# A change to a kernel

A Trainium2 kernel in raw Bass. Each change is traced through the code before it is run; then its result is given, and at the end why.

## The inputs

The reference program's inputs, by name, type and shape:

~~~text
x: float32 [4, 256, 256]
itok_BxS_13_99985: int32 [4, 256]
ctx_2048: float32 [4, 256, 256]
L0_ffn_gate_w: float32 [8, 256]
L0_ffn_w1: float32 [8, 176, 256]
L0_ffn_w2: float32 [8, 256, 176]
L0_ffn_w3: float32 [8, 176, 256]
L0_ffn_sw1: float32 [352, 256]
L0_ffn_sw2: float32 [256, 352]
L0_ffn_sw3: float32 [352, 256]
~~~

## The kernel

This version passes the check below.

~~~python
from contextlib import ExitStack
import concourse.bass as bass
from concourse import mybir
P = 128
T, D = 1024, 256
KD = D // P
HALVES = 2
TH = T // HALVES
TT = TH // P
EA = 4
FA = 256
IDS_PER_EXPERT = 12500 // EA
EB, IB = 8, 176
SHARED = 2 * IB
SHARED_TILES = -(-SHARED // P)
ROUTED_TILES = EB * IB // P
TILES_B = SHARED_TILES + ROUTED_TILES
WCOLS = 2 * KD * P + D
EPS = 1e-5
E_FLOAT = 2.718281828459045
TILES_A = EA * FA // P
STEPS_A = HALVES * TILES_A
STEPS_B = HALVES * TILES_B
STEPS = STEPS_A + STEPS_B
LAG_A = 2
RAW = 4
TOP = 2
AT_LN1_STATS, AT_LN1_NORM, AT_LN1_TURN = 0, 2, 4
AT_LN2A_STATS, AT_LN2A_NORM, AT_LN2A_TURN, AT_GATE_A, AT_ROUTE_A = 9, 10, 12, 13, 14
B0 = STEPS_A
AT_DENSE_A = B0 + 1
AT_LN2B_STATS, AT_LN2B_NORM, AT_LN2B_TURN, AT_GATE_B, AT_ROUTE_B = B0 + 1, B0 + 2, B0 + 5, B0 + 7, B0 + 8
AT_DENSE_B = B0 + 11
AT_OUT_A = B0 + TILES_B + 1
F32 = mybir.dt.float32
F32R = mybir.dt.float32r
I32 = mybir.dt.int32
U32 = mybir.dt.uint32
ALU = mybir.AluOpType
ACT = mybir.ActivationFunctionType
AX_X = mybir.AxisListType.X
def build(nc, x, tok, ctx_t, gate_t, w_b, consts, sel, out):
    x_tiles = x.rearrange("(t p) d -> p t d", p=P)
    out_tiles = out.rearrange("(t p) d -> p t d", p=P)
    with ExitStack() as ctx:
        def sb(name, shape, dt=F32):
            return ctx.enter_context(nc.sbuf_tensor(name, shape, dt))
        def bank(name):
            return ctx.enter_context(nc.psum_tensor(name, [P, 512], F32))
        def sem(name):
            return ctx.enter_context(nc.semaphore(name))
        xt = sb("xt", [P, HALVES * TT, D])
        ids = sb("ids", [P, T])
        cst = sb("cst", [P, P + TT * EB])
        ident = cst[:, 0:P]
        iota = cst[:, P:P + TT * EB].rearrange("p (t e) -> p t e", t=TT)
        sel_r = sb("sel_r", [P, ROUTED_TILES * P], F32R)
        c_raw = sb("c_raw", [P, EA, KD * D])
        c_hi = sb("c_hi", [P, EA, KD * D], F32R)
        c_lo = sb("c_lo", [P, EA, KD * D], F32R)
        w_raw = sb("w_raw", [P, RAW, WCOLS])
        w_hi = sb("w_hi", [P, TILES_B, WCOLS], F32R)
        w_lo = sb("w_lo", [P, TILES_B, WCOLS], F32R)
        sel_raw = w_raw[:, 0:2, :].rearrange("p a n -> p (a n)")[:, 0:ROUTED_TILES * P]
        g_raw = sb("g_raw", [P, KD, EB])
        g_hl = sb("g_hl", [P, KD, 2 * EB], F32R)
        stat = sb("stat", [P, TT, 6])
        mv = sb("mv", [P, TT, 2])
        var_eps = sb("var_eps", [P, TT])
        rstd = sb("rstd", [P, TT])
        power = sb("power", [P, TT])
        base_e = sb("base_e", [P, TT, EB])
        hn = sb("hn", [P, TT, D])
        ht_hi = [sb(f"ht_hi{s}", [P, KD, T], F32R) for s in range(2)]
        ht_lo = [sb(f"ht_lo{s}", [P, KD, T], F32R) for s in range(2)]
        tm = sb("tm", [P, 2, TH])
        sg = sb("sg", [P, 2, TH])
        hb = sb("hb", [P, 2, TH])
        ids_raw = hb[:, :, :].rearrange("p a n -> p (a n)").bitcast(I32)
        h_hi = [sb(f"h_hi{s}", [P, TH], F32R) for s in range(3)]
        h_lo = [sb(f"h_lo{s}", [P, TH], F32R) for s in range(3)]
        logit = sb("logit", [P, TT, EB])
        lmax = sb("lmax", [P, TT])
        lsub = sb("lsub", [P, TT, EB])
        lexp = sb("lexp", [P, TT, EB])
        lsum = sb("lsum", [P, TT])
        lrec = sb("lrec", [P, TT])
        score = sb("score", [P, TT, EB])
        top_w = sb("top_w", [P, TT, 8])
        top_i = sb("top_i", [P, TT, 8], U32)
        top_if = sb("top_if", [P, TT, TOP])
        hit = sb("hit", [P, TOP, TT, EB])
        part = sb("part", [P, TOP, TT, EB])
        dense = sb("dense", [P, TT, EB])
        dense_hl = sb("dense_hl", [P, TT, P])
        dense_r = sb("dense_r", [P, TT, EB], F32R)
        dense_t = [sb(f"dense_t{h}", [P, TH], F32R) for h in range(HALVES)]
        work = [bank(f"work{b}") for b in range(4)]
        acc = [bank(f"acc{b}") for b in range(4)]
        x_in = [sem(f"x_in{h}") for h in range(HALVES)]
        ids_in, cst_in, sel_in, g_in = sem("ids_in"), sem("cst_in"), sem("sel_in"), sem("g_in")
        c_in = [sem(f"c_in{e}") for e in range(EA)]
        w_in = [sem(f"w_in{s}") for s in range(RAW)]
        out_done = sem("out_done")
        fills = sem("fills")
        resid = sem("resid")
        stats, moments, vars_ready = sem("stats"), sem("moments"), sem("vars_ready")
        rstds, normed = sem("rstds"), sem("normed")
        turned = sem("turned")
        ht_his, ht_los = sem("ht_his"), sem("ht_los")
        ids_step, ids_ready = sem("ids_step"), sem("ids_ready")
        c_his, c_los, w_his, w_los = sem("c_his"), sem("c_los"), sem("w_his"), sem("w_los")
        sel_ready, g_his, g_los = sem("sel_ready"), sem("g_his"), sem("g_los")
        up_a = sem("up_a")
        up_b = sem("up_b")
        spread = sem("spread")
        masked = sem("masked")
        weighted = sem("weighted")
        silus, hiddens = sem("silus"), sem("hiddens")
        hid_his, hid_los = sem("hid_his"), sem("hid_los")
        downs = sem("downs")
        gated = sem("gated")
        route = sem("route")
        shifted, exps = sem("shifted"), sem("exps")
        dense_ready, dense_turned, dense_copied = sem("dense_ready"), sem("dense_turned"), sem("dense_copied")
        summed = sem("summed")
        block = ctx.enter_context(nc.Block())
        def half_a(n):
            return n // TILES_A
        def half_b(n):
            return (n - B0) // TILES_B
        def tile_b(n):
            return (n - B0) % TILES_B
        def routed(n):
            return n >= B0 and tile_b(n) >= SHARED_TILES
        def routed_before(n):
            return sum(routed(m) for m in range(B0, n))
        def f32(ap):
            return ap.bitcast(F32)
        @block.sync
        def _(sp):
            sp.dma_start(xt[:, 0:TT, :], x_tiles[:, 0:TT, :]).then_inc(x_in[0], 16)
            sp.dma_start(c_raw[:, 0, :], ctx_t[0]).then_inc(c_in[0], 16)
            sp.dma_start(xt[:, TT:2 * TT, :], x_tiles[:, TT:2 * TT, :]).then_inc(x_in[1], 16)
            for e in range(1, EA):
                sp.dma_start(c_raw[:, e, :], ctx_t[e]).then_inc(c_in[e], 16)
            sp.dma_start(sel_raw, sel).then_inc(sel_in, 16)
            for g in range(TILES_B):
                if g == 0:
                    sp.wait_ge(sel_ready, 1)
                if g >= RAW:
                    sp.wait_ge(w_los, g - RAW + 1)
                sp.dma_start(w_raw[:, g % RAW, :], w_b[g]).then_inc(w_in[g % RAW], 16)
            for h in range(HALVES):
                for b in range(2):
                    sp.wait_ge(summed, 2 * h + b + 1)
                    sp.dma_start(out_tiles[:, TT * h + 2 * b:TT * h + 2 * b + 2, :],
                                 xt[:, TT * h + 2 * b:TT * h + 2 * b + 2, :]).then_inc(out_done, 16)
            sp.wait_ge(out_done, 16 * 2 * HALVES)
        @block.gpsimd
        def _(pool):
            pool.memset(power[:, :], -0.5).then_inc(fills, 1)
            pool.memset(base_e[:, :, :], E_FLOAT).then_inc(fills, 1)
            pool.memset(dense_hl[:, :, :], 0.0).then_inc(fills, 1)
            pool.wait_ge(fills, 3)
            def rsqrt(n):
                pool.wait_ge(vars_ready, n + 1)
                if n >= 1:
                    pool.wait_ge(normed, TT * n)
                pool.tensor_tensor(rstd[:, :], var_eps[:, :], power[:, :], ALU.pow).then_inc(rstds, 1)
            def exponent(h):
                pool.wait_ge(shifted, h + 1)
                pool.tensor_tensor(lexp[:, :, :], base_e[:, :, :], lsub[:, :, :], ALU.pow).then_inc(exps, 1)
            rsqrt(0)
            for e in range(EA):
                pool.wait_ge(c_his, e + 1)
                pool.tensor_tensor(c_lo[:, e, :], c_raw[:, e, :], f32(c_hi[:, e, :]),
                                   ALU.subtract).then_inc(c_los, 1)
            rsqrt(1)
            for g in range(TILES_B):
                pool.wait_ge(w_his, g + 1)
                pool.tensor_tensor(w_lo[:, g, :], w_raw[:, g % RAW, :], f32(w_hi[:, g, :]),
                                   ALU.subtract).then_inc(w_los, 1)
                if g == AT_LN2A_STATS - 1:
                    rsqrt(2)
            exponent(0)
            rsqrt(3)
            exponent(1)
        @block.scalar
        def _(act):
            act.dma_start(cst[:, :], consts).then_inc(cst_in, 16)
            act.dma_start(ids_raw, tok.partition_broadcast(P)).then_inc(ids_in, 16)
            act.dma_start(g_raw[:, :, :], gate_t).then_inc(g_in, 16)
            nc.scalar.preload_act_table(ACT.Silu)
            def ctx_hi(e):
                act.wait_ge(c_in[e], 16)
                act.activation(c_hi[:, e, :], c_raw[:, e, :], ACT.Copy).then_inc(c_his, 1)
            def turn_hi(n, k, src):
                s, h = n // 2, n % 2
                act.wait_ge(turned, KD * n + k + 1)
                act.activation(ht_hi[s][:, k, TH * h:TH * h + TH], src[:, :], ACT.Copy).then_inc(ht_his, 1)
            def dense_copy(h):
                act.wait_ge(dense_turned, h + 1)
                act.activation(dense_t[h][:, :], work[3][:, :], ACT.Copy).then_inc(dense_copied, 1)
            ctx_hi(0)
            for k in range(KD):
                turn_hi(0, k, work[2 + k])
            for e in range(1, EA):
                ctx_hi(e)
            act.wait_ge(sel_in, 16)
            act.activation(sel_r[:, :], sel_raw, ACT.Copy).then_inc(sel_ready, 1)
            for n in range(STEPS):
                if n < B0:
                    act.wait_ge(masked, n + 1)
                    src = tm[:, n % 2, :]
                else:
                    act.wait_ge(up_a, n + 1)
                    src = work[0][:, :]
                if n >= 2:
                    act.wait_ge(hiddens, n - 1)
                act.activation(sg[:, n % 2, :], src, ACT.Silu).then_inc(silus, 1)
                act.wait_ge(hiddens, n + 1)
                if n >= 3:
                    act.wait_ge(downs, n - 2)
                act.activation(h_hi[n % 3][:, :], hb[:, n % 2, :], ACT.Copy).then_inc(hid_his, 1)
                if 1 <= n <= TILES_B:
                    g = n - 1
                    act.wait_ge(w_in[g % RAW], 16 * (g // RAW + 1))
                    act.activation(w_hi[:, g, :], w_raw[:, g % RAW, :], ACT.Copy).then_inc(w_his, 1)
                if n == AT_LN1_TURN:
                    for k in range(KD):
                        turn_hi(1, k, work[2 + k])
                if n == AT_LN2A_TURN:
                    for k in range(KD):
                        turn_hi(2, k, work[2 + k])
                for k in range(KD):
                    if n == AT_LN2B_TURN + k:
                        turn_hi(3, k, work[3])
                if n == AT_DENSE_A:
                    dense_copy(0)
                if n == AT_DENSE_B:
                    dense_copy(1)
        @block.vector
        def _(dve):
            def norm_stats(n):
                h = n % 2
                if n < 2:
                    dve.wait_ge(x_in[h], 16)
                else:
                    dve.wait_ge(downs, TILES_A * (h + 1))
                    for b in range(2):
                        rows = xt[:, TT * h + 2 * b:TT * h + 2 * b + 2, :].rearrange("p t d -> p (t d)")
                        dve.tensor_tensor(rows, acc[2 * h + b][:, :], rows, ALU.add).then_inc(resid, 1)
                    dve.wait_ge(resid, 2 * (h + 1))
                for t in range(TT):
                    dve.bn_stats(stat[:, t, :], xt[:, TT * h + t, :]).then_inc(stats, 1)
                for t in range(TT):
                    dve.wait_ge(stats, TT * n + t + 1)
                    dve.bn_aggr(mv[:, t, :], stat[:, t, :]).then_inc(moments, 1)
                dve.wait_ge(moments, TT * (n + 1))
                dve.tensor_scalar(var_eps[:, :], mv[:, :, 1], EPS, None, ALU.add).then_inc(vars_ready, 1)
            def norm_apply(n):
                h = n % 2
                dve.wait_ge(rstds, n + 1)
                if n >= 1:
                    dve.wait_ge(turned, KD * n)
                for t in range(TT):
                    dve.tensor_scalar(hn[:, t, :], xt[:, TT * h + t, :], mv[:, t, 0:1], rstd[:, t:t + 1],
                                      ALU.subtract, ALU.mult).then_inc(normed, 1)
            def turn_lo(n, k, src):
                s, h = n // 2, n % 2
                dve.wait_ge(ht_his, KD * n + k + 1)
                dve.tensor_tensor(ht_lo[s][:, k, TH * h:TH * h + TH], src[:, :],
                                  f32(ht_hi[s][:, k, TH * h:TH * h + TH]), ALU.subtract).then_inc(ht_los, 1)
            def expert_ids(h):
                cols = slice(TH * h, TH * h + TH)
                if h == 0:
                    dve.wait_ge(ids_in, 16)
                dve.tensor_scalar(ids[:, cols], ids_raw[:, cols], float(IDS_PER_EXPERT), None,
                                  ALU.is_ge).then_inc(ids_step, 1)
                for e in range(2, EA):
                    dve.wait_ge(ids_step, (EA - 1) * h + e - 1)
                    dve.scalar_tensor_tensor(out=ids[:, cols], in0=ids_raw[:, cols],
                                             scalar=float(e * IDS_PER_EXPERT), in1=ids[:, cols],
                                             op0=ALU.is_ge, op1=ALU.add).then_inc(ids_step, 1)
            LINKS = 15
            def link(h, i, ins):
                ins.then_inc(route, 1)
                dve.wait_ge(route, LINKS * h + i + 1)
            def bc(ap):
                return ap.unsqueeze(2).broadcast_to([P, TT, EB])
            def route_logits(h):
                dve.wait_ge(gated, h + 1)
                if h >= 1:
                    dve.wait_ge(exps, h)
                link(h, 0, dve.tensor_reduce(
                    logit[:, :, :], work[3][:, 0:TT * 2 * EB].rearrange("p (t s e) -> p t e s", t=TT, s=2),
                    AX_X, ALU.add))
                link(h, 1, dve.tensor_reduce(lmax[:, :], logit[:, :, :], AX_X, ALU.max))
                dve.tensor_tensor(lsub[:, :, :], logit[:, :, :], bc(lmax[:, :]),
                                  ALU.subtract).then_inc(shifted, 1)
            def route_weights(h):
                dve.wait_ge(exps, h + 1)
                link(h, 2, dve.tensor_reduce(lsum[:, :], lexp[:, :, :], AX_X, ALU.add))
                link(h, 3, dve.reciprocal(lrec[:, :], lsum[:, :]))
                link(h, 4, dve.tensor_tensor(score[:, :, :], lexp[:, :, :], bc(lrec[:, :]), ALU.mult))
                for t in range(TT):
                    ins = dve.max(top_w[:, t, :], score[:, t, :])
                link(h, 5, ins)
                for t in range(TT):
                    ins = dve.max_index(top_i[:, t, :], top_w[:, t, :], score[:, t, :])
                link(h, 6, ins)
                link(h, 7, dve.tensor_copy(top_if[:, :, :], top_i[:, :, 0:TOP]))
                for r in range(TOP):
                    ins = dve.tensor_tensor(hit[:, r, :, :], iota, bc(top_if[:, :, r]), ALU.is_equal)
                link(h, 8, ins)
                for r in range(TOP):
                    ins = dve.tensor_tensor(part[:, r, :, :], hit[:, r, :, :], bc(top_w[:, :, r]), ALU.mult)
                link(h, 9, ins)
                link(h, 10, dve.tensor_tensor(dense[:, :, :], part[:, 0, :, :], part[:, 1, :, :], ALU.add))
                link(h, 11, dve.tensor_copy(dense_r[:, :, :], dense[:, :, :]))
                if h == 0:
                    dve.wait_ge(fills, 3)
                else:
                    dve.wait_ge(dense_turned, h)
                dve.tensor_copy(dense_hl[:, :, 0:EB], f32(dense_r[:, :, :])).then_inc(dense_ready, 1)
                dve.tensor_tensor(dense_hl[:, :, EB:2 * EB], dense[:, :, :], f32(dense_r[:, :, :]),
                                  ALU.subtract).then_inc(dense_ready, 1)
                dve.wait_ge(dense_ready, 2 * (h + 1))
                dve.sem_inc(route, LINKS - 12)
            def hidden_lo(n):
                dve.wait_ge(hid_his, n + 1)
                if n >= 3:
                    dve.wait_ge(downs, n - 2)
                dve.tensor_tensor(h_lo[n % 3][:, :], hb[:, n % 2, :], f32(h_hi[n % 3][:, :]),
                                  ALU.subtract).then_inc(hid_los, 1)
            def output(h):
                dve.wait_ge(downs, B0 + TILES_B * (h + 1))
                for b in range(2):
                    rows = xt[:, TT * h + 2 * b:TT * h + 2 * b + 2, :].rearrange("p t d -> p (t d)")
                    dve.tensor_tensor(rows, acc[2 * h + b][:, :], rows, ALU.add).then_inc(summed, 1)
            norm_stats(0)
            expert_ids(0)
            norm_apply(0)
            for k in range(KD):
                turn_lo(0, k, work[2 + k])
            for n in range(STEPS):
                h_in = hb[:, n % 2, :]
                if n < B0:
                    h, e = half_a(n), n % TILES_A // (FA // P)
                    dve.wait_ge(up_a, n + 1)
                    if n == 0:
                        dve.wait_ge(ids_step, EA - 1)
                    if n == 1:
                        dve.wait_ge(ids_step, 2 * (EA - 1))
                    if n >= 2:
                        dve.wait_ge(silus, n - 1)
                        dve.wait_ge(hiddens, n - 1)
                    dve.scalar_tensor_tensor(out=tm[:, n % 2, :], in0=ids[:, TH * h:TH * h + TH],
                                             scalar=float(e), in1=work[n % 2][:, :], op0=ALU.is_equal,
                                             op1=ALU.mult).then_inc(masked, 1)
                    if n >= 1:
                        hidden_lo(n - 1)
                    dve.wait_ge(silus, n + 1)
                    if n >= 2:
                        dve.wait_ge(hid_los, n - 1)
                    dve.tensor_tensor(h_in, sg[:, n % 2, :], tm[:, n % 2, :], ALU.mult).then_inc(hiddens, 1)
                else:
                    hidden_lo(n - 1)
                    gate = sg[:, n % 2, :]
                    dve.wait_ge(silus, n + 1)
                    if routed(n):
                        dve.wait_ge(spread, routed_before(n) + 1)
                        dve.tensor_tensor(tm[:, n % 2, :], work[2][:, :], gate, ALU.mult).then_inc(weighted, 1)
                        dve.wait_ge(weighted, routed_before(n) + 1)
                        gate = tm[:, n % 2, :]
                    dve.wait_ge(up_b, n - B0 + 1)
                    dve.wait_ge(hid_los, n - 1)
                    dve.tensor_tensor(h_in, work[1][:, :], gate, ALU.mult).then_inc(hiddens, 1)
                if n == AT_LN1_STATS:
                    norm_stats(1)
                    expert_ids(1)
                if n == AT_LN1_NORM:
                    norm_apply(1)
                    dve.wait_ge(g_in, 16)
                    dve.tensor_copy(g_hl[:, :, 0:EB], g_raw[:, :, :]).then_inc(g_his, 1)
                    dve.wait_ge(g_his, 1)
                    dve.tensor_tensor(g_hl[:, :, EB:2 * EB], g_raw[:, :, :], f32(g_hl[:, :, 0:EB]),
                                      ALU.subtract).then_inc(g_los, 1)
                if n == AT_LN1_TURN:
                    for k in range(KD):
                        turn_lo(1, k, work[2 + k])
                if n == AT_LN2A_STATS:
                    norm_stats(2)
                if n == AT_LN2A_NORM:
                    norm_apply(2)
                if n == AT_LN2A_TURN:
                    for k in range(KD):
                        turn_lo(2, k, work[2 + k])
                if n == AT_GATE_A:
                    dve.wait_ge(cst_in, 16)
                    route_logits(0)
                if n == AT_ROUTE_A:
                    route_weights(0)
                if n == AT_LN2B_STATS:
                    norm_stats(3)
                if n == AT_LN2B_NORM:
                    norm_apply(3)
                for k in range(KD):
                    if n == AT_LN2B_TURN + k:
                        turn_lo(3, k, work[3])
                if n == AT_GATE_B:
                    route_logits(1)
                if n == AT_ROUTE_B:
                    route_weights(1)
                if n == AT_OUT_A:
                    output(0)
            hidden_lo(STEPS - 1)
            output(1)
        @block.tensor
        def _(pe):
            def turn(n, k, dst):
                pe.wait_ge(normed, TT * (n + 1))
                if n >= 1:
                    pe.wait_ge(ht_los, KD * n - KD + k + 1)
                for t in range(TT):
                    mm = pe.transpose(dst[:, P * t:P * t + P], hn[:, t, P * k:P * k + P], ident)
                mm.then_inc(turned, 1)
            def up_passes(dst, hi, lo, s, h):
                cols = slice(TH * h, TH * h + TH)
                for k in range(KD):
                    for w, v in ((hi, ht_hi[s]), (hi, ht_lo[s]), (lo, ht_hi[s])):
                        mm = pe.matmul(dst[:, :], w(k), v[:, k, cols], start=(k == 0 and w is hi and v is ht_hi[s]),
                                       stop=(k == KD - 1 and w is lo))
                return mm
            def up(n):
                if n < B0:
                    h, e, f = half_a(n), n % TILES_A // (FA // P), n % (FA // P)
                    pe.wait_ge(c_los, e + 1)
                    pe.wait_ge(ht_los, KD * (h + 1))
                    if n >= 2:
                        pe.wait_ge(masked, n - 1)
                    up_passes(work[n % 2], lambda k: c_hi[:, e, D * k + P * f:D * k + P * f + P],
                              lambda k: c_lo[:, e, D * k + P * f:D * k + P * f + P], 0, h).then_inc(up_a, 1)
                    return
                h, g = half_b(n), tile_b(n)
                if routed(n):
                    r = routed_before(n)
                    if r == 0:
                        pe.wait_ge(sel_ready, 1)
                    pe.wait_ge(dense_copied, h + 1)
                    if r >= 1:
                        pe.wait_ge(weighted, r)
                    j = g - SHARED_TILES
                    pe.matmul(work[2][:, :], sel_r[:, P * j:P * j + P], dense_t[h][:, :],
                              start=True, stop=True).then_inc(spread, 1)
                pe.wait_ge(w_los, g + 1)
                pe.wait_ge(ht_los, KD * (2 + h + 1))
                if n == B0:
                    pe.wait_ge(masked, STEPS_A)
                else:
                    pe.wait_ge(silus, n)
                up_passes(work[0], lambda k: w_hi[:, g, P * k:P * k + P],
                          lambda k: w_lo[:, g, P * k:P * k + P], 1, h).then_inc(up_a, 1)
                if n > B0:
                    pe.wait_ge(hiddens, n)
                up_passes(work[1], lambda k: w_hi[:, g, P * (KD + k):P * (KD + k) + P],
                          lambda k: w_lo[:, g, P * (KD + k):P * (KD + k) + P], 1, h).then_inc(up_b, 1)
            def down(n):
                if n < B0:
                    h, first, last = half_a(n), n % TILES_A == 0, n % TILES_A == TILES_A - 1
                    e, f = n % TILES_A // (FA // P), n % (FA // P)
                    hi, lo = c_hi[:, e, D * f:D * f + D], c_lo[:, e, D * f:D * f + D]
                else:
                    h, g = half_b(n), tile_b(n)
                    first, last = g == 0, g == TILES_B - 1
                    hi, lo = w_hi[:, g, WCOLS - D:WCOLS], w_lo[:, g, WCOLS - D:WCOLS]
                    if first:
                        pe.wait_ge(resid, 2 * (h + 1))
                pe.wait_ge(hid_los, n + 1)
                for t in range(TT):
                    rows, cols = slice(P * t, P * t + P), slice(D * (t % 2), D * (t % 2) + D)
                    for i, (v, w) in enumerate(((h_hi, hi), (h_hi, lo), (h_lo, hi))):
                        mm = pe.matmul(acc[2 * h + t // 2][:, cols], v[n % 3][:, rows], w,
                                       start=(first and i == 0 and t % 2 == 0), stop=(last and i == 2),
                                       skip_group_check=True)
                mm.then_inc(downs, 1)
            def gate(h):
                pe.wait_ge(g_los, 1)
                pe.wait_ge(ht_los, KD * (2 + h + 1))
                for t in range(TT):
                    rows = slice(TH * h + P * t, TH * h + P * t + P)
                    for k in range(KD):
                        for v in (ht_hi[1], ht_lo[1]):
                            mm = pe.matmul(work[3][:, 2 * EB * t:2 * EB * t + 2 * EB], v[:, k, rows], g_hl[:, k, :],
                                           start=(k == 0 and v is ht_hi[1]), stop=(k == KD - 1 and v is ht_lo[1]))
                mm.then_inc(gated, 1)
            def dense_turn(h):
                pe.wait_ge(dense_ready, 2 * (h + 1))
                for t in range(TT):
                    mm = pe.transpose(work[3][:, P * t:P * t + P], dense_hl[:, t, :], ident)
                mm.then_inc(dense_turned, 1)
            pe.wait_ge(cst_in, 16)
            for k in range(KD):
                turn(0, k, work[2 + k])
            for n in range(STEPS):
                up(n)
                if n == AT_LN1_TURN:
                    for k in range(KD):
                        turn(1, k, work[2 + k])
                if n == AT_LN2A_TURN:
                    for k in range(KD):
                        turn(2, k, work[2 + k])
                if n == AT_GATE_A:
                    gate(0)
                if n == AT_DENSE_A:
                    dense_turn(0)
                for k in range(KD):
                    if n == AT_LN2B_TURN + k:
                        if k == 0:
                            pe.wait_ge(dense_copied, 1)
                        else:
                            pe.wait_ge(ht_los, KD * 3 + k)
                        turn(3, k, work[3])
                if n == AT_GATE_B:
                    gate(1)
                if n == AT_DENSE_B:
                    dense_turn(1)
                if n < B0:
                    if n >= LAG_A:
                        down(n - LAG_A)
                else:
                    if n == B0:
                        down(n - LAG_A)
                    down(n - 1)
            down(STEPS - 1)
def kernel(**inputs):
    import numpy as np
    import concourse.bacc as bacc
    from concourse.bass_utils import run_bass_kernel_spmd as run
    x = np.asarray(inputs["x"])
    tok = np.ascontiguousarray(np.asarray(inputs["itok_BxS_13_99985"]).reshape(T))
    c = np.asarray(inputs["ctx_2048"])
    ctx_t = np.ascontiguousarray(c.transpose(0, 2, 1).reshape(EA, KD, P, D).transpose(0, 2, 1, 3).reshape(EA, P, KD * D))
    def hidden_rows(shared, experts):
        s = np.zeros((SHARED_TILES * P, D), shared.dtype)
        s[:SHARED] = shared
        return np.concatenate([s, experts.reshape(EB * IB, D)]).reshape(TILES_B, P, D)
    def width_major(rows):
        return rows.transpose(0, 2, 1).reshape(TILES_B, KD, P, P).transpose(0, 2, 1, 3).reshape(TILES_B, P, KD * P)
    a = {k: np.asarray(inputs["L0_ffn_" + k]) for k in ("gate_w", "w1", "w2", "w3", "sw1", "sw2", "sw3")}
    w_b = np.ascontiguousarray(np.concatenate([
        width_major(hidden_rows(a["sw1"], a["w1"])), width_major(hidden_rows(a["sw3"], a["w3"])),
        hidden_rows(a["sw2"].T, a["w2"].transpose(0, 2, 1))], axis=2))
    gate_t = np.ascontiguousarray(a["gate_w"].T.reshape(KD, P, EB).transpose(1, 0, 2))
    consts = np.concatenate([np.eye(P, dtype=np.float32),
                             np.tile(np.arange(EB, dtype=np.float32), (P, TT))], axis=1)
    owner = np.arange(EB * IB) // IB
    sel = np.zeros((P, EB * IB), np.float32)
    sel[:2 * EB] = np.tile(owner == np.arange(EB)[:, None], (2, 1))
    nc = bacc.Bacc("TRN2", target_bir_lowering=False, num_devices=1)
    arrays, args = {}, []
    for name, v in (("x", np.ascontiguousarray(x.reshape(T, D))), ("tok", tok), ("ctx_t", ctx_t),
                    ("gate_t", gate_t), ("w_b", w_b), ("consts", consts), ("sel", sel)):
        arrays[name] = v
        args.append(nc.dram_tensor(name, v.shape, mybir.dt.from_np(v.dtype), kind="ExternalInput").ap())
    args.append(nc.dram_tensor("out", (T, D), F32, kind="ExternalOutput").ap())
    build(nc, *args)
    r = run(nc, [arrays], core_ids=[0])
    return r.results[0]["out"].reshape(x.shape)
~~~

## The check

Each version is built for the chip and then run in the instruction-level simulator with its race detector on. The run must end, and the outputs must be finite and agree with the reference within bounds. A version can fail by a data race, a semaphore race, a deadlock, NaN or inf, wrong values, a read of memory that it has not written, or a refusal by the build. The simulator fills memory that was never written with NaN and refuses most reads of bytes that still belong to an earlier tile.

## Change 1, to the kernel above

~~~diff
--- before.py
+++ after.py
@@ -25,13 +25,14 @@
 LAG_A = 2
 RAW = 4
 TOP = 2
-AT_LN1_STATS, AT_LN1_NORM, AT_LN1_TURN = 0, 2, 4
-AT_LN2A_STATS, AT_LN2A_NORM, AT_LN2A_TURN, AT_GATE_A, AT_ROUTE_A = 9, 10, 12, 13, 14
 B0 = STEPS_A
-AT_DENSE_A = B0 + 1
-AT_LN2B_STATS, AT_LN2B_NORM, AT_LN2B_TURN, AT_GATE_B, AT_ROUTE_B = B0 + 1, B0 + 2, B0 + 5, B0 + 7, B0 + 8
-AT_DENSE_B = B0 + 11
-AT_OUT_A = B0 + TILES_B + 1
+LN1B = dict(stats=0, apply=3, turn=5, copy=6)
+LN2A = dict(stats=9, apply=11, turn=12, copy=13)
+LN2B = dict(stats=B0 + 2, apply=B0 + 4, turn=B0 + 6, copy=B0 + 6)
+ROUTE = [dict(gate=14, logits=14, weights=B0, turn=B0 + 1),
+         dict(gate=B0 + 8, logits=B0 + 9, weights=B0 + 11, turn=B0 + 12)]
+OUT_A = B0 + TILES_B + 1
+W_LO_IN_A = 8
 F32 = mybir.dt.float32
 F32R = mybir.dt.float32r
 I32 = mybir.dt.int32
@@ -97,7 +98,7 @@
         dense_t = [sb(f"dense_t{h}", [P, TH], F32R) for h in range(HALVES)]
         work = [bank(f"work{b}") for b in range(4)]
         acc = [bank(f"acc{b}") for b in range(4)]
-        x_in = [sem(f"x_in{h}") for h in range(HALVES)]
+        x_in = [sem(f"x_in{i}") for i in range(2 * HALVES)]
         ids_in, cst_in, sel_in, g_in = sem("ids_in"), sem("cst_in"), sem("sel_in"), sem("g_in")
         c_in = [sem(f"c_in{e}") for e in range(EA)]
         w_in = [sem(f"w_in{s}") for s in range(RAW)]
@@ -117,13 +118,15 @@
         masked = sem("masked")
         weighted = sem("weighted")
         silus, hiddens = sem("silus"), sem("hiddens")
-        hid_his, hid_los = sem("hid_his"), sem("hid_los")
+        hid_his = sem("hid_his")
+        hid_los_a, hid_los_b = sem("hid_los_a"), sem("hid_los_b")
         downs = sem("downs")
         gated = sem("gated")
         route = sem("route")
         shifted, exps = sem("shifted"), sem("exps")
         dense_ready, dense_turned, dense_copied = sem("dense_ready"), sem("dense_turned"), sem("dense_copied")
-        summed = sem("summed")
+        first_pairs = sem("first_pairs")
+        results = sem("results")
         block = ctx.enter_context(nc.Block())
         def half_a(n):
             return n // TILES_A
@@ -135,13 +138,20 @@
             return n >= B0 and tile_b(n) >= SHARED_TILES
         def routed_before(n):
             return sum(routed(m) for m in range(B0, n))
+        def hidden_split(eng, n):
+            if n < B0:
+                eng.wait_ge(hid_los_a, n + 1)
+            else:
+                eng.wait_ge(hid_los_b, n - B0 + 1)
         def f32(ap):
             return ap.bitcast(F32)
         @block.sync
         def _(sp):
-            sp.dma_start(xt[:, 0:TT, :], x_tiles[:, 0:TT, :]).then_inc(x_in[0], 16)
+            for i in range(2):
+                sp.dma_start(xt[:, 2 * i:2 * i + 2, :], x_tiles[:, 2 * i:2 * i + 2, :]).then_inc(x_in[i], 16)
             sp.dma_start(c_raw[:, 0, :], ctx_t[0]).then_inc(c_in[0], 16)
-            sp.dma_start(xt[:, TT:2 * TT, :], x_tiles[:, TT:2 * TT, :]).then_inc(x_in[1], 16)
+            for i in range(2, 4):
+                sp.dma_start(xt[:, 2 * i:2 * i + 2, :], x_tiles[:, 2 * i:2 * i + 2, :]).then_inc(x_in[i], 16)
             for e in range(1, EA):
                 sp.dma_start(c_raw[:, e, :], ctx_t[e]).then_inc(c_in[e], 16)
             sp.dma_start(sel_raw, sel).then_inc(sel_in, 16)
@@ -153,7 +163,7 @@
                 sp.dma_start(w_raw[:, g % RAW, :], w_b[g]).then_inc(w_in[g % RAW], 16)
             for h in range(HALVES):
                 for b in range(2):
-                    sp.wait_ge(summed, 2 * h + b + 1)
+                    sp.wait_ge(results, 2 * h + b + 1)
                     sp.dma_start(out_tiles[:, TT * h + 2 * b:TT * h + 2 * b + 2, :],
                                  xt[:, TT * h + 2 * b:TT * h + 2 * b + 2, :]).then_inc(out_done, 16)
             sp.wait_ge(out_done, 16 * 2 * HALVES)
@@ -171,25 +181,40 @@
             def exponent(h):
                 pool.wait_ge(shifted, h + 1)
                 pool.tensor_tensor(lexp[:, :, :], base_e[:, :, :], lsub[:, :, :], ALU.pow).then_inc(exps, 1)
+            def weights_lo(g):
+                pool.wait_ge(w_his, g + 1)
+                pool.tensor_tensor(w_lo[:, g, :], w_raw[:, g % RAW, :], f32(w_hi[:, g, :]),
+                                   ALU.subtract).then_inc(w_los, 1)
             rsqrt(0)
             for e in range(EA):
                 pool.wait_ge(c_his, e + 1)
                 pool.tensor_tensor(c_lo[:, e, :], c_raw[:, e, :], f32(c_hi[:, e, :]),
                                    ALU.subtract).then_inc(c_los, 1)
-            rsqrt(1)
-            for g in range(TILES_B):
-                pool.wait_ge(w_his, g + 1)
-                pool.tensor_tensor(w_lo[:, g, :], w_raw[:, g % RAW, :], f32(w_hi[:, g, :]),
-                                   ALU.subtract).then_inc(w_los, 1)
-                if g == AT_LN2A_STATS - 1:
+            for n in range(STEPS_A):
+                pool.wait_ge(hid_his, n + 1)
+                if n >= 3:
+                    pool.wait_ge(downs, n - 2)
+                pool.tensor_tensor(h_lo[n % 3][:, :], hb[:, n % 2, :], f32(h_hi[n % 3][:, :]),
+                                   ALU.subtract).then_inc(hid_los_a, 1)
+                if n == LN1B["stats"]:
+                    rsqrt(1)
+                if n == LN2A["stats"]:
                     rsqrt(2)
-            exponent(0)
+                if n % 2 == 1 and n // 2 < W_LO_IN_A:
+                    weights_lo(n // 2)
+                if n == ROUTE[0]["logits"]:
+                    exponent(0)
+            rest = list(range(W_LO_IN_A, TILES_B))
+            weights_lo(rest[0])
+            weights_lo(rest[1])
             rsqrt(3)
+            for g in rest[2:]:
+                weights_lo(g)
             exponent(1)
         @block.scalar
         def _(act):
+            act.dma_start(ids_raw, tok.partition_broadcast(P)).then_inc(ids_in, 16)
             act.dma_start(cst[:, :], consts).then_inc(cst_in, 16)
-            act.dma_start(ids_raw, tok.partition_broadcast(P)).then_inc(ids_in, 16)
             act.dma_start(g_raw[:, :, :], gate_t).then_inc(g_in, 16)
             nc.scalar.preload_act_table(ACT.Silu)
             def ctx_hi(e):
@@ -202,6 +227,7 @@
             def dense_copy(h):
                 act.wait_ge(dense_turned, h + 1)
                 act.activation(dense_t[h][:, :], work[3][:, :], ACT.Copy).then_inc(dense_copied, 1)
+            split_at = [2 * g for g in range(W_LO_IN_A)] + [B0 + g for g in range(TILES_B - W_LO_IN_A)]
             ctx_hi(0)
             for k in range(KD):
                 turn_hi(0, k, work[2 + k])
@@ -219,52 +245,51 @@
                 if n >= 2:
                     act.wait_ge(hiddens, n - 1)
                 act.activation(sg[:, n % 2, :], src, ACT.Silu).then_inc(silus, 1)
+                if n == LN1B["copy"]:
+                    for k in range(KD):
+                        turn_hi(1, k, work[2 + k])
+                if n == LN2A["copy"]:
+                    for k in range(KD):
+                        turn_hi(2, k, work[2 + k])
                 act.wait_ge(hiddens, n + 1)
                 if n >= 3:
                     act.wait_ge(downs, n - 2)
                 act.activation(h_hi[n % 3][:, :], hb[:, n % 2, :], ACT.Copy).then_inc(hid_his, 1)
-                if 1 <= n <= TILES_B:
-                    g = n - 1
+                if n in split_at:
+                    g = split_at.index(n)
                     act.wait_ge(w_in[g % RAW], 16 * (g // RAW + 1))
                     act.activation(w_hi[:, g, :], w_raw[:, g % RAW, :], ACT.Copy).then_inc(w_his, 1)
-                if n == AT_LN1_TURN:
-                    for k in range(KD):
-                        turn_hi(1, k, work[2 + k])
-                if n == AT_LN2A_TURN:
-                    for k in range(KD):
-                        turn_hi(2, k, work[2 + k])
                 for k in range(KD):
-                    if n == AT_LN2B_TURN + k:
+                    if n == LN2B["copy"] + k:
                         turn_hi(3, k, work[3])
-                if n == AT_DENSE_A:
-                    dense_copy(0)
-                if n == AT_DENSE_B:
-                    dense_copy(1)
+                for h in range(HALVES):
+                    if n == ROUTE[h]["turn"]:
+                        dense_copy(h)
         @block.vector
         def _(dve):
-            def norm_stats(n):
+            def norm_stats(n, b):
                 h = n % 2
                 if n < 2:
-                    dve.wait_ge(x_in[h], 16)
+                    dve.wait_ge(x_in[2 * h + b], 16)
                 else:
                     dve.wait_ge(downs, TILES_A * (h + 1))
-                    for b in range(2):
-                        rows = xt[:, TT * h + 2 * b:TT * h + 2 * b + 2, :].rearrange("p t d -> p (t d)")
-                        dve.tensor_tensor(rows, acc[2 * h + b][:, :], rows, ALU.add).then_inc(resid, 1)
-                    dve.wait_ge(resid, 2 * (h + 1))
-                for t in range(TT):
+                    rows = xt[:, TT * h + 2 * b:TT * h + 2 * b + 2, :].rearrange("p t d -> p (t d)")
+                    dve.tensor_tensor(rows, acc[2 * h + b][:, :], rows, ALU.add).then_inc(resid, 1)
+                    dve.wait_ge(resid, 2 * h + b + 1)
+                for t in range(2 * b, 2 * b + 2):
                     dve.bn_stats(stat[:, t, :], xt[:, TT * h + t, :]).then_inc(stats, 1)
-                for t in range(TT):
+                for t in range(2 * b, 2 * b + 2):
                     dve.wait_ge(stats, TT * n + t + 1)
                     dve.bn_aggr(mv[:, t, :], stat[:, t, :]).then_inc(moments, 1)
-                dve.wait_ge(moments, TT * (n + 1))
-                dve.tensor_scalar(var_eps[:, :], mv[:, :, 1], EPS, None, ALU.add).then_inc(vars_ready, 1)
-            def norm_apply(n):
+                if b == 1:
+                    dve.wait_ge(moments, TT * (n + 1))
+                    dve.tensor_scalar(var_eps[:, :], mv[:, :, 1], EPS, None, ALU.add).then_inc(vars_ready, 1)
+            def norm_apply(n, b):
                 h = n % 2
                 dve.wait_ge(rstds, n + 1)
                 if n >= 1:
                     dve.wait_ge(turned, KD * n)
-                for t in range(TT):
+                for t in range(2 * b, 2 * b + 2):
                     dve.tensor_scalar(hn[:, t, :], xt[:, TT * h + t, :], mv[:, t, 0:1], rstd[:, t:t + 1],
                                       ALU.subtract, ALU.mult).then_inc(normed, 1)
             def turn_lo(n, k, src):
@@ -333,15 +358,47 @@
                 if n >= 3:
                     dve.wait_ge(downs, n - 2)
                 dve.tensor_tensor(h_lo[n % 3][:, :], hb[:, n % 2, :], f32(h_hi[n % 3][:, :]),
-                                  ALU.subtract).then_inc(hid_los, 1)
-            def output(h):
-                dve.wait_ge(downs, B0 + TILES_B * (h + 1))
+                                  ALU.subtract).then_inc(hid_los_b, 1)
+            def output(h, b):
+                if b == 0:
+                    dve.wait_ge(first_pairs, h + 1)
+                else:
+                    dve.wait_ge(downs, B0 + TILES_B * (h + 1))
+                rows = xt[:, TT * h + 2 * b:TT * h + 2 * b + 2, :].rearrange("p t d -> p (t d)")
+                dve.tensor_tensor(rows, acc[2 * h + b][:, :], rows, ALU.add).then_inc(results, 1)
+            def between(n):
+                for m, at in ((1, LN1B), (2, LN2A), (3, LN2B)):
+                    for b in range(2):
+                        if n == at["stats"] + b:
+                            norm_stats(m, b)
+                        if n == at["apply"] + (b if m != 2 else 0):
+                            norm_apply(m, b)
+                    for k in range(KD):
+                        if m < 3 and n == at["copy"]:
+                            turn_lo(m, k, work[2 + k])
+                        if m == 3 and n == at["copy"] + k:
+                            turn_lo(m, k, work[3])
+                if n == 2:
+                    dve.wait_ge(g_in, 16)
+                    dve.tensor_copy(g_hl[:, :, 0:EB], g_raw[:, :, :]).then_inc(g_his, 1)
+                    dve.wait_ge(g_his, 1)
+                    dve.tensor_tensor(g_hl[:, :, EB:2 * EB], g_raw[:, :, :], f32(g_hl[:, :, 0:EB]),
+                                      ALU.subtract).then_inc(g_los, 1)
+                for h in range(HALVES):
+                    if n == ROUTE[h]["logits"]:
+                        dve.wait_ge(cst_in, 16)
+                        route_logits(h)
+                    if n == ROUTE[h]["weights"]:
+                        route_weights(h)
                 for b in range(2):
-                    rows = xt[:, TT * h + 2 * b:TT * h + 2 * b + 2, :].rearrange("p t d -> p (t d)")
-                    dve.tensor_tensor(rows, acc[2 * h + b][:, :], rows, ALU.add).then_inc(summed, 1)
-            norm_stats(0)
+                    if n == OUT_A + b:
+                        output(0, b)
+            for b in range(2):
+                norm_stats(0, b)
             expert_ids(0)
-            norm_apply(0)
+            for b in range(2):
+                norm_apply(0, b)
+            expert_ids(1)
             for k in range(KD):
                 turn_lo(0, k, work[2 + k])
             for n in range(STEPS):
@@ -350,8 +407,6 @@
                     h, e = half_a(n), n % TILES_A // (FA // P)
                     dve.wait_ge(up_a, n + 1)
                     if n == 0:
-                        dve.wait_ge(ids_step, EA - 1)
-                    if n == 1:
                         dve.wait_ge(ids_step, 2 * (EA - 1))
                     if n >= 2:
                         dve.wait_ge(silus, n - 1)
@@ -359,14 +414,14 @@
                     dve.scalar_tensor_tensor(out=tm[:, n % 2, :], in0=ids[:, TH * h:TH * h + TH],
                                              scalar=float(e), in1=work[n % 2][:, :], op0=ALU.is_equal,
                                              op1=ALU.mult).then_inc(masked, 1)
-                    if n >= 1:
-                        hidden_lo(n - 1)
+                    between(n)
                     dve.wait_ge(silus, n + 1)
                     if n >= 2:
-                        dve.wait_ge(hid_los, n - 1)
+                        hidden_split(dve, n - 2)
                     dve.tensor_tensor(h_in, sg[:, n % 2, :], tm[:, n % 2, :], ALU.mult).then_inc(hiddens, 1)
                 else:
-                    hidden_lo(n - 1)
+                    if n > B0:
+                        hidden_lo(n - 1)
                     gate = sg[:, n % 2, :]
                     dve.wait_ge(silus, n + 1)
                     if routed(n):
@@ -375,48 +430,12 @@
                         dve.wait_ge(weighted, routed_before(n) + 1)
                         gate = tm[:, n % 2, :]
                     dve.wait_ge(up_b, n - B0 + 1)
-                    dve.wait_ge(hid_los, n - 1)
+                    hidden_split(dve, n - 2)
                     dve.tensor_tensor(h_in, work[1][:, :], gate, ALU.mult).then_inc(hiddens, 1)
-                if n == AT_LN1_STATS:
-                    norm_stats(1)
-                    expert_ids(1)
-                if n == AT_LN1_NORM:
-                    norm_apply(1)
-                    dve.wait_ge(g_in, 16)
-                    dve.tensor_copy(g_hl[:, :, 0:EB], g_raw[:, :, :]).then_inc(g_his, 1)
-                    dve.wait_ge(g_his, 1)
-                    dve.tensor_tensor(g_hl[:, :, EB:2 * EB], g_raw[:, :, :], f32(g_hl[:, :, 0:EB]),
-                                      ALU.subtract).then_inc(g_los, 1)
-                if n == AT_LN1_TURN:
-                    for k in range(KD):
-                        turn_lo(1, k, work[2 + k])
-                if n == AT_LN2A_STATS:
-                    norm_stats(2)
-                if n == AT_LN2A_NORM:
-                    norm_apply(2)
-                if n == AT_LN2A_TURN:
-                    for k in range(KD):
-                        turn_lo(2, k, work[2 + k])
-                if n == AT_GATE_A:
-                    dve.wait_ge(cst_in, 16)
-                    route_logits(0)
-                if n == AT_ROUTE_A:
-                    route_weights(0)
-                if n == AT_LN2B_STATS:
-                    norm_stats(3)
-                if n == AT_LN2B_NORM:
-                    norm_apply(3)
-                for k in range(KD):
-                    if n == AT_LN2B_TURN + k:
-                        turn_lo(3, k, work[3])
-                if n == AT_GATE_B:
-                    route_logits(1)
-                if n == AT_ROUTE_B:
-                    route_weights(1)
-                if n == AT_OUT_A:
-                    output(0)
+                    between(n)
             hidden_lo(STEPS - 1)
-            output(1)
+            for b in range(2):
+                output(1, b)
         @block.tensor
         def _(pe):
             def turn(n, k, dst):
@@ -477,13 +496,15 @@
                     hi, lo = w_hi[:, g, WCOLS - D:WCOLS], w_lo[:, g, WCOLS - D:WCOLS]
                     if first:
                         pe.wait_ge(resid, 2 * (h + 1))
-                pe.wait_ge(hid_los, n + 1)
+                hidden_split(pe, n)
                 for t in range(TT):
                     rows, cols = slice(P * t, P * t + P), slice(D * (t % 2), D * (t % 2) + D)
                     for i, (v, w) in enumerate(((h_hi, hi), (h_hi, lo), (h_lo, hi))):
                         mm = pe.matmul(acc[2 * h + t // 2][:, cols], v[n % 3][:, rows], w,
                                        start=(first and i == 0 and t % 2 == 0), stop=(last and i == 2),
                                        skip_group_check=True)
+                    if n >= B0 and last and t == 1:
+                        mm.then_inc(first_pairs, 1)
                 mm.then_inc(downs, 1)
             def gate(h):
                 pe.wait_ge(g_los, 1)
@@ -505,34 +526,29 @@
                 turn(0, k, work[2 + k])
             for n in range(STEPS):
                 up(n)
-                if n == AT_LN1_TURN:
-                    for k in range(KD):
-                        turn(1, k, work[2 + k])
-                if n == AT_LN2A_TURN:
-                    for k in range(KD):
-                        turn(2, k, work[2 + k])
-                if n == AT_GATE_A:
-                    gate(0)
-                if n == AT_DENSE_A:
-                    dense_turn(0)
+                if n < B0:
+                    if n >= LAG_A:
+                        down(n - LAG_A)
+                else:
+                    if n == B0:
+                        down(n - LAG_A)
+                    down(n - 1)
+                for m, at in ((1, LN1B), (2, LN2A)):
+                    if n == at["turn"]:
+                        for k in range(KD):
+                            turn(m, k, work[2 + k])
                 for k in range(KD):
-                    if n == AT_LN2B_TURN + k:
+                    if n == LN2B["turn"] + k:
                         if k == 0:
                             pe.wait_ge(dense_copied, 1)
                         else:
                             pe.wait_ge(ht_los, KD * 3 + k)
                         turn(3, k, work[3])
-                if n == AT_GATE_B:
-                    gate(1)
-                if n == AT_DENSE_B:
-                    dense_turn(1)
-                if n < B0:
-                    if n >= LAG_A:
-                        down(n - LAG_A)
-                else:
-                    if n == B0:
-                        down(n - LAG_A)
-                    down(n - 1)
+                for h in range(HALVES):
+                    if n == ROUTE[h]["gate"]:
+                        gate(h)
+                    if n == ROUTE[h]["turn"]:
+                        dense_turn(h)
             down(STEPS - 1)
 def kernel(**inputs):
     import numpy as np
~~~

### Trace

1. Hunks in order.
- Constants become the tables `LN1B`, `LN2A`, `LN2B`, `ROUTE`, `OUT_A`, `W_LO_IN_A`.
- `x_in` goes from 2 to 4 semaphores. `hid_los` splits into `hid_los_a` and `hid_los_b`. `summed` becomes `results`, and `first_pairs` is new. `hidden_split` is new.
- SP loads x in four pieces.
- Pool takes over `h_lo` for part A, and `rsqrt`, `weights_lo` and `exponent` are interleaved with it.
- ACT swaps two loads, moves `turn_hi` ahead of the `hiddens` wait, and splits weights at `split_at`.
- DVE halves `norm_stats`, `norm_apply` and `output` by b, moves `expert_ids(1)` ahead of the loop, and gains `between(n)`.
- PE runs `down` before the turns and gates.

2. Constants: TILES_A=8, B0=16, TILES_B=14, STEPS=44. ROUTE[0] is gate 14, logits 14, weights 16, turn 17. ROUTE[1] is 24, 25, 27, 28. LN2B is stats 18 and 19, apply 20 and 21, turn/copy 22 and 23. OUT_A is 31.

3. x loads. DMA i fills xt tiles 2i and 2i+1. `norm_stats(n, b)` waits `x_in[2 * h + b]` and reads tiles 4h+2b and 4h+2b+1. For h=1, b=1 that is semaphore 3 and tiles 6, 7, an exact match, with one DMA per semaphore.

4. Does `ids_raw`, which aliases `hb`, get overwritten early? `expert_ids(1)` now precedes the loop, and step 0 waits `ids_step` 2*3=6 before any `hiddens` write. All six ops are complete by then. The in-place chain still waits (EA-1)*h+e-1.

5. Pool `h_lo`. `pool.wait_ge(hid_his, n + 1)` orders the read of h_hi and, through ACT's own wait on `hiddens`, the read of hb. `downs >= n-2` means down(n-3) has finished with slot n%3. DVE rewrites hb[n%2] after `hidden_split(dve, n - 2)`: n=2 waits hid_los_a 1, n=16 waits 15, n=17 waits 16, n=18 waits hid_los_b 1. ACT rewrites h_hi at n+3 after down(n), which itself waited for the split. The operands are SBUF only, so the Trainium skill's rule that GpSimd has no PSUM access is met, and each core stays on its own partitions.

6. Hand-over at B0. DVE skips `hidden_lo(15)`, which Pool does. DVE's first own slot is h_lo[16%3=1], with wait downs 14, so down(13), the last reader of slot 1, is done. PE at n=16 runs down(14) and down(15) with hid_los_a 15 and 16, and down(16) at n=17 waits hid_los_b 1. Each of the two semaphores has one producing engine, so no count mixes.

7. Could Pool block itself? After h_lo(0), `rsqrt(1)` waits vars_ready 2, given by `norm_stats(1,1)` in between(1). That needs up_a 2 and x_in[3]; PE steps 0 and 1 run no `down`. After h_lo(9), `rsqrt(2)` waits vars_ready 3 from between(10), which needs up_a 11; PE's down(7) and down(8) need only hid_los_a 8 and 9, both already given. Pool at n=14 waits `shifted` 1 from between(14), whose gate(0) follows down(12), needing hid_los_a 13. No cycle.

8. Weight splits. ACT makes w_hi(g) at 2g for g=0..7, then at 16..21 for g=8..13. Pool does g=0..7 at n=1,3,...,15, always one step later. Then come 8 and 9, `rsqrt(3)`, and 10..13. `rsqrt(3)` needs vars_ready 4 from between(19). PE up to step 25 needs only w_los 10, so step 19 is reachable. DMA g=12 waits w_los 9 and g=13 waits 10, both before rsqrt(3), so ACT at 20 and 21 does not hang. Slot reuse is still covered by w_los g-3.

9. LN1B: apply in between(3) and between(4), waiting rstds 2 and turned 2. PE turn(1) at n=5 waits normed 8 and ht_los 1 and 2, so both readers have left work[2] and work[3]. The copies at n=6 run after silu(6) is issued on ACT and before DVE's wait on silus 7; turned 4 is from PE step 5, already past. up(8) needs ht_los 4, given in between(6). No ring forms.

10. LN2A: downs 8 comes from down(7) at PE n=9. Apply at 11 performs both b. turn(2) at 12 waits normed 12; copies at 13 give ht_los 6, which gate(0) at 14 waits before writing work[3]. The resid waits are 2h+b+1, so 1, 2, 3, 4; down(16) waits 2 and down(30) waits 4.

11. Statistics reuse. Does norm_stats(1,0) overwrite mv while norm_apply(0) reads? DVE has waited up_a 1, which follows turned and normed 4. var_eps before the second write: rstds 1 was waited. `rsqrt(n)` waits normed TT*n before rewriting rstd. The later rounds repeat this through ht_his and rstds.

12. work[3] sequence: gate(0) at 14, read in between(14); dense_turn(0) at 17 after dense_ready 2 from between(16); ACT copy at 17. turn(3,0) at 22 waits dense_copied 1; turn(3,1) at 23 waits ht_los 7, given in between(22). gate(1) at 24 waits ht_los 8; dense_turn(1) at 28 waits dense_ready 4 from between(27), which waits exps 2. Pool's final exponent(1) needs w_his 14 (ACT 21) and shifted 2 (between(25)). PE down(16), now before dense_turn(0), needs hidden_lo(16) at the head of DVE step 17, after between(16). All of it advances.

13. `route` keeps 12 links plus sem_inc 3, totalling 15 per half. The first routed step of half 1 is 33, after dense_copy(1) at 28; half 0's is 19, after the copy at 17.

14. Early output. `first_pairs` fires on t=1, i=2 of the last down, when both column halves of acc[0] or acc[2] are finished. The Trainium skill states that MATMULs start and complete in program order. PE then writes the other bank, so DVE's read does not share a bank. output(0,0) at 31 waits 1 (down(29), PE step 30); output(0,1) waits downs 30. output(1,0) waits 2. SP waits results 1..4 in the same order as the DVE increments.

15. Remaining: g_hl is built once at n=2, before gate(0) waits g_los. The ACT load swap changes no waiter, since each load has its own semaphore. Each DVE op keeps at most one PSUM input.

16. Forecast: no fault found. The riskiest new access is Pool's h_lo write and hb read; it is closed by `pool.wait_ge(downs, n - 2)` and `hidden_split(dve, n - 2)`. The longest wait chain, through `rsqrt(3)`, also resolves.

Verdict before the run: it passes the check (chance of passing: 88 in 100).

### Result

The version passed the check.

## Why change 1 passed

A near version deadlocked:

~~~text
DeadlockException: Deadlock detected!
simulate(): machine quiescent with 7 timeline(s) still parked — deadlock:
  Core 0: ACT waits for DVE, DVE waits for ACT.
  Core 0: ACT is stuck at I-258 (EventSemaphore, just before kernel.py:245): hiddens (Sem142) is 6 and must be >= 7. DVE I-634 (TensorTensor, kernel.py:415) would add 1, but comes 3 instructions after I-629, where DVE is stuck; 37 more instructions would add to it.
  Core 0: DVE is stuck at I-629 (TensorTensor, kernel.py:292): ht_his (Sem125) is 2 and must be >= 3. ACT I-263 (Activation, kernel.py:220) would add 1, but comes 3 instructions after I-258, where ACT is stuck; 5 more instructions would add to it.
[cut]
~~~

From that version to this one (the hunks that bear on the fault; 8 others are left out):

~~~diff
--- before.py
+++ after.py
@@ -240,4 +246,10 @@
                     act.wait_ge(hiddens, n - 1)
                 act.activation(sg[:, n % 2, :], src, ACT.Silu).then_inc(silus, 1)
+                if n == LN1B["copy"]:
+                    for k in range(KD):
+                        turn_hi(1, k, work[2 + k])
+                if n == LN2A["copy"]:
+                    for k in range(KD):
+                        turn_hi(2, k, work[2 + k])
                 act.wait_ge(hiddens, n + 1)
                 if n >= 3:
@@ -248,10 +260,4 @@
                     act.wait_ge(w_in[g % RAW], 16 * (g // RAW + 1))
                     act.activation(w_hi[:, g, :], w_raw[:, g % RAW, :], ACT.Copy).then_inc(w_his, 1)
-                if n == LN1B["copy"]:
-                    for k in range(KD):
-                        turn_hi(1, k, work[2 + k])
-                if n == LN2A["copy"]:
-                    for k in range(KD):
-                        turn_hi(2, k, work[2 + k])
                 for k in range(KD):
                     if n == LN2B["copy"] + k:
~~~

The easiest place to break is the new position of `between(n)`. For n < B0, DVE now runs it before the `hiddens` increment of step n.

At n = 6 it calls `turn_lo(1, 0, ...)`, which waits for `ht_his` KD*1+0+1 = 3. ACT must therefore issue `turn_hi(1, ...)` before its own `act.wait_ge(hiddens, n + 1)`. The lines that hold are `if n == LN1B["copy"]:` with its loop, placed directly after the Silu. The matching `LN2A["copy"]` lines do the same at n = 13.

The near version had both blocks after that wait. Its message shows the ring: ACT waits for `hiddens` 7 and has 6, so n = 6. DVE waits for `ht_his` 3 and has 2. Each missing increment comes 3 instructions behind the other engine's stop. The LN2A ring at n = 13 would have the same form (not run).

The deciding rule comes from the code and the message: each engine takes its own instructions in program order, so a wait blocks the increments behind it.

In the starting kernel, ACT's copies also stood after the wait. There DVE called `turn_lo` after its `hiddens` write, which protected them. `LN2B` still has that order, since part B calls `between(n)` after the write.

On a chip. No chip run of this version is shown, and a pass in the simulator leaves that open.

The trace in hindsight. The forecast was right. Step 9 decided it: it places the copies at n=6 after silu(6) and before DVE's wait on silus 7, with the turns from PE step 5 already past. That is the order whose loss deadlocked the near version. Step 10 gives the counts for LN2A but does not spell out where ACT's copies stand against `hiddens`. Step 16 named Pool's `h_lo` as riskiest, while the near run broke at the ACT and DVE ring that step 9 had closed. The pass settles for the simulator the doubts on Pool's waits in step 7 and on the `rsqrt(3)` chain in step 8.

To carry over. When one engine's work is moved ahead of the increment it gives in a loop step, check that every partner it waits on issues its half before that partner waits for the same increment. Check parts of the loop that keep the old order separately.
